# A change to a kernel

A Trainium2 kernel in Tile for eight cores. Each change is traced through the code before it is run; then its result is given, and at the end why.

## The inputs

From the reference program:

~~~python
kernel_name = 'mk_seq_preln_d1_jaxref_r8_fae5c9'
_drawn_inputs = setup_float32
def setup_float32(seed: int=0):
    np.random.seed(seed)
    _w = jnp.asarray
    def _L0_attn_setup():
        import math
        import jax, jax.numpy as jnp
        import numpy as np
        B, T, D = (2, 256, 256)
        H = 16
        HD = D // H
        key = jax.random.key(0)
        k1, k2, k3 = jax.random.split(key, 3)
        x = jax.random.normal(k1, (B, T, D), dtype=jnp.float32)
        w_attn = jax.random.normal(k2, (D, 3 * D), dtype=jnp.float32) * (1.0 / math.sqrt(D))
        w_proj = jax.random.normal(k3, (D, D), dtype=jnp.float32) * (1.0 / math.sqrt(D))
        return {'x': x, 'w_attn': w_attn, 'w_proj': w_proj}
    _L0_attn_in = _L0_attn_setup()
    def _L0_ffn_setup():
        import jax, jax.numpy as jnp
        import numpy as np
        from jax import lax
        H = 256
        I = 128
        E = 32
        K = 4
        SH_I = 256
        EPS = 1e-06
        def _rmsnorm(x, w, eps=EPS):
            var = jnp.mean(jnp.square(x.astype(jnp.float32)), axis=-1, keepdims=True)
            return (x * lax.rsqrt(var + eps)).astype(x.dtype) * w
        key = jax.random.key(0)
        ks = jax.random.split(key, 8)
        s = lambda d: 1.0 / np.sqrt(d)
        return {'x': jax.random.normal(ks[0], (2, 256, H), jnp.float32), 'norm_w': jnp.ones((H,), jnp.float32), 'router_w': jax.random.normal(ks[1], (E, H), jnp.float32) * s(H), 'w1': jax.random.normal(ks[2], (E, H, 2 * I), jnp.float32) * s(H), 'w2': jax.random.normal(ks[3], (E, I, H), jnp.float32) * s(I), 'sg': jax.random.normal(ks[4], (H, SH_I), jnp.float32) * s(H), 'su': jax.random.normal(ks[5], (H, SH_I), jnp.float32) * s(H), 'sd': jax.random.normal(ks[6], (SH_I, H), jnp.float32) * s(SH_I)}
    _L0_ffn_in = _L0_ffn_setup()
    _d = {'L0_attn_x': _L0_attn_in['x'], 'L0_attn_w_attn': _L0_attn_in['w_attn'], 'L0_attn_w_proj': _L0_attn_in['w_proj'], 'L0_ffn_norm_w': _L0_ffn_in['norm_w'], 'L0_ffn_router_w': _L0_ffn_in['router_w'], 'L0_ffn_w1': _L0_ffn_in['w1'], 'L0_ffn_w2': _L0_ffn_in['w2'], 'L0_ffn_sg': _L0_ffn_in['sg'], 'L0_ffn_su': _L0_ffn_in['su'], 'L0_ffn_sd': _L0_ffn_in['sd']}
    _x0 = _d['L0_attn_x']
    _d['L0_attn_x'] = jax.random.normal(jax.random.fold_in(jax.random.key(0), 1), (1, 1024, 256), dtype=_x0.dtype)
    del _x0
    return _d
def setup_float32(seed=0):
    import zlib
    import numpy as np
    out = dict(_drawn_inputs(seed))
    spreads = {'L0_ffn_norm_w': (1.0, 0.2)}
    factors = {}
    for name, (base, spread) in spreads.items():
        noise = np.random.default_rng([zlib.crc32(name.encode()), seed]).standard_normal(out[name].shape)
        drawn = base * np.exp(spread * noise) if base else spread * noise
        out[name] = jnp.asarray(drawn.astype(out[name].dtype))
    for name, factor in factors.items():
        out[name] = (out[name] * factor).astype(out[name].dtype)
    return out
def setup_inputs():
    return {k: jnp.asarray(v).astype(jnp.bfloat16) for k, v in setup_float32(0).items()}
~~~

## The kernel

This version passes the check below.

~~~python
from concourse import mybir
import concourse.bass as bass
ACT = mybir.ActivationFunctionType
ALU = mybir.AluOpType
BF = mybir.dt.bfloat16
F32 = mybir.dt.float32
G8 = [list(range(8))]
E = 32
def input_shard_spec():
    return {"L0_attn_x": (None, ("core_a", "core_b", "hbm"), None)}
def kernel(tc, ins, outs):
    nc = tc.nc
    x, wat, wpr = ins["L0_attn_x"], ins["L0_attn_w_attn"], ins["L0_attn_w_proj"]
    out = outs[0]
    PE, DVE, POOL, SP = mybir.EngineType.PE, mybir.EngineType.DVE, mybir.EngineType.Pool, mybir.EngineType.SP
    ACTE = mybir.EngineType.Activation
    from contextlib import ExitStack
    with ExitStack() as es:
        cst = es.enter_context(tc.sbuf_pool(name="cst", bufs=1))
        wk = es.enter_context(tc.sbuf_pool(name="wk", bufs=1))
        rot = es.enter_context(tc.sbuf_pool(name="rot", bufs=3))
        pbig = es.enter_context(tc.psum_pool(name="pbig", bufs=2))
        pms = es.enter_context(tc.psum_pool(name="pms", bufs=1))
        pacc = es.enter_context(tc.psum_pool(name="pacc", bufs=1))
        es.enter_context(tc.manual_schedule(engines={PE, DVE, POOL, ACTE, SP}))
        xs = cst.tile([128, 256], BF, name="xs")
        nc.sync.dma_start(out=xs[:], in_=x[0])
        watt = cst.tile([128, 2, 768], BF, name="watt")
        nc.scalar.dma_start(out=watt[:], in_=wat[:, :].rearrange("(k p) c -> p k c", p=128))
        rws = cst.tile([E, 256], BF, name="rws")
        nc.sync.dma_start(out=rws[:], in_=ins["L0_ffn_router_w"][:, :])
        nw = cst.tile([128, 2], BF, name="nw")
        nc.sync.dma_start(out=nw[:], in_=ins["L0_ffn_norm_w"][:].rearrange("(k p) -> p k", p=128))
        wpro = cst.tile([128, 2, 256], BF, name="wpro")
        nc.sync.dma_start(out=wpro[:], in_=wpr[:, :].rearrange("(k p) c -> p k c", p=128))
        wd = []
        def wload(o, i, after=None):
            d = nc.sync.dma_start(out=o, in_=i)
            if after is None and len(wd) >= 11:
                after = wd[-4]
            if after is not None:
                tc.add_manual_dep(d.ins, after.ins.name, mybir.DependencyInfo(
                    mybir.DependencyClass.Sync, mybir.DependencyReason.DATA), reason="pace")
            wd.append(d)
        w1 = cst.tile([128, E + 2, 2, 256], BF, name="w1")
        w2 = cst.tile([128, E + 2, 256], BF, name="w2")
        sg = ins["L0_ffn_sg"][:, :].rearrange("(k p) (s c) -> p s k c", p=128, s=2)
        su = ins["L0_ffn_su"][:, :].rearrange("(k p) (s c) -> p s k c", p=128, s=2)
        for s in range(2):
            wload(w1[:, s, :, 0:128], sg[:, s])
            wload(w1[:, s, :, 128:256], su[:, s])
        w1v = ins["L0_ffn_w1"][:, :, :].rearrange("e (k p) c -> p e k c", p=128)
        w2v = ins["L0_ffn_w2"][:, :, :].rearrange("e p c -> p e c")
        wload(w1[:, 2:4], w1v[:, 0:2])
        wload(w2[:, 0:2, :], ins["L0_ffn_sd"][:, :].rearrange("(s p) c -> p s c", p=128))
        wload(w1[:, 4:6], w1v[:, 2:4])
        wsrc = cst.tile([128, 512], BF, name="wsrc")
        nc.vector.memset(wsrc[:], 0.0)
        wps = pacc.tile([128, 512], F32, name="wps", tag="macc")
        def warm_pe(n):
            for _ in range(n):
                nc.tensor.matmul(wps[:], wsrc[:, 0:128], wsrc[:], start=True, stop=True)
        warm_pe(8)
        ident = cst.tile([128, 128], BF, name="ident")
        nc.gpsimd.memset(ident[:], 0.0)
        nc.gpsimd.affine_select(out=ident[:], in_=ident[:], pattern=[[-1, 128]], compare_op=ALU.not_equal,
                                fill=1.0, base=0, channel_multiplier=1)
        mhalf = cst.tile([128, 1], F32, name="mhalf")
        nc.gpsimd.memset(mhalf[:], -0.5)
        cmask = cst.tile([128, 128], BF, name="cmask")
        nc.gpsimd.memset(cmask[:], 3e38)
        nc.gpsimd.affine_select(out=cmask[:], in_=cmask[:], pattern=[[1, 128]], compare_op=ALU.is_ge,
                                fill=0.0, base=0, channel_multiplier=-1)
        vaug = wk.tile([128, 8, 2, 17], BF, name="vaug")
        nc.vector.memset(vaug[:], 1.0)
        qka = wk.tile([64, 2, 8, 128], BF, name="qka")
        nc.vector.memset(qka[0:33, 1].bitcast(F32), 1.0019378662109375)
        nc.vector.memset(qka[0:33, 0], 0.0)
        warm = cst.tile([1, 1], F32, name="warm")
        nc.scalar.activation(warm[:], mhalf[0:1, :], ACT.Exp)
        def tile_on(sl, shape, dt, name):
            return wk.tile([128] + shape, dt, name=name)[sl]
        def ln_stats(src, sl, nm, mul=1.0, eps=1e-5):
            st = tile_on(sl, [6], F32, f"st{nm}")
            nc.vector.bn_stats(st, src)
            mv = tile_on(sl, [2], F32, f"mv{nm}")
            nc.vector.bn_aggr(mv, st)
            ve = tile_on(sl, [1], F32, f"ve{nm}")
            nc.vector.tensor_scalar(ve, mv[:, 1:2], mul, eps, ALU.mult, ALU.add)
            r = tile_on(sl, [1], F32, f"r{nm}")
            nc.gpsimd.tensor_tensor(r, ve, mhalf[sl, :], ALU.pow)
            return mv, r
        mv0, r0 = ln_stats(xs[:], slice(0, 128), "0")
        chunks = [(0, 4), (4, 8)]
        xrx = wk.tile([128, 256], BF, name="xrx")
        yr = [wk.tile([128, 2, 8, 16], BF, name=f"yr{ci}") for ci in range(2)]
        oc = [wk.tile([128, qb - qa, 256], BF, name=f"oc{ci}") for ci, (qa, qb) in enumerate(chunks)]
        cc = es.enter_context(tc.collective(
            replica_groups=G8, shared_outs=[qka[:], vaug[:], xrx[:]] + [t[:] for t in yr] + [t[:] for t in oc], sems=7))
        sqk, sv, sx, sy0, sy1, so0, so1 = cc.sems
        sy, so = (sy0, sy1), (so0, so1)
        inc = cc.remote_dma_broadcast_einops(xrx[:], xs[:], remote_sem=sx, rearrange="R (S i) d -> S (R i) d",
                                             sizes=dict(S=8))
        cc.wait_inc(sx, inc, acquire=[xrx[:]])
        xn = wk.tile([128, 256], BF, name="xn")
        nc.vector.tensor_scalar(xn[:], xs[:], mv0[:, 0:1], r0[:, 0:1], ALU.subtract, ALU.mult)
        xnT = wk.tile([128, 2, 128], BF, name="xnT")
        tp = pms.tile([128, 2, 128], BF, name="tp", tag="ms")
        for k in range(2):
            nc.tensor.transpose(tp[:, k, :], xn[:, k * 128:(k + 1) * 128], ident[:])
        nc.vector.tensor_copy(xnT[:], tp[:])
        qkp = [pbig.tile([128, 2, 128], F32, name=f"qkp{g}", tag="big") for g in range(2)]
        vp = pms.tile([128, 256], F32, name="vp", tag="gb")
        for g in range(2):
            for s in range(2):
                c0 = s * 256 + g * 128
                for k in range(2):
                    nc.tensor.matmul(qkp[g][:, s, :], watt[:, k, c0:c0 + 128], xnT[:, k, :], start=k == 0, stop=k == 1)
        for k in range(2):
            nc.tensor.matmul(vp[:], xnT[:, k, :], watt[:, k, 512:768], start=k == 0, stop=k == 1)
        qk = [wk.tile([128, 2, 128], BF, name=f"qk{g}") for g in range(2)]
        nc.vector.tensor_copy(qk[0][:], qkp[0][:])
        nc.scalar.copy(qk[1][:], qkp[1][:])
        vs = wk.tile([128, 256], BF, name="vs")
        evac = nc.vector.tensor_copy(vs[:], vp[:])
        wload(w2[:, 2:4], w2v[:, 0:2], after=evac)
        wload(w2[:, 4:6], w2v[:, 2:4])
        for b in range(4, E, 2):
            wload(w1[:, 2 + b:4 + b], w1v[:, b:b + 2])
            if b % 4 == 2:
                wload(w2[:, b:b + 4], w2v[:, b - 2:b + 2])
        inc = 0
        for g in range(2):
            inc += cc.remote_dma_broadcast_einops(qka[32 * g + 1:32 * g + 17], qk[g][:], remote_sem=sqk,
                                                  rearrange="R (S p) a t -> S p a R t")
        cc.wait_inc(sqk, inc, acquire=[qka[:]])
        inc = cc.remote_dma_broadcast_einops(vaug[:, :, :, 0:16], vs[:].rearrange("t (g s d) -> t g s d", g=2, s=8),
                                             remote_sem=sv, rearrange="R t g S d -> S t R g d")
        cc.wait_inc(sv, inc, acquire=[vaug[:]])
        rwT = cst.tile([128, 2, E], BF, name="rwT")
        tpr = pms.tile([128, 2, E], BF, name="tpr", tag="ms")
        for k in range(2):
            nc.tensor.transpose(tpr[:, k, :], rws[:, k * 128:(k + 1) * 128], ident[0:E, 0:E])
        nc.vector.tensor_copy(rwT[:], tpr[:])
        yps = {}
        def scores(ci, kb):
            qa, qb = chunks[ci]
            q0 = max(qa, kb)
            N = (qb - q0) * 128
            sp = pbig.tile([128, 2, 512], F32, name="sp", tag="big")
            for h in range(2):
                r = slice(32 * h, 32 * h + 17)
                nc.tensor.matmul(sp[:, h, 0:N], qka[r, 1, kb, :], qka[r, 0, q0:qb, :], start=True, stop=True)
            pt = rot.tile([128, 2, 512], BF, name="pt", tag="pt", bufs=4)
            nc.scalar.activation(pt[:, :, 0:N], sp[:, :, 0:N], ACT.Exp, scale=0.25)
            return pt
        def mask(ci, kb, pt):
            if kb >= chunks[ci][0]:
                nc.vector.tensor_tensor(pt[:, :, 0:128], pt[:, :, 0:128],
                                        cmask[:].unsqueeze(1).broadcast_to([128, 2, 128]), ALU.min)
        def values(ci, kb, pt):
            qa, qb = chunks[ci]
            q0 = max(qa, kb)
            if kb == 0:
                yps[ci] = pacc.tile([128, qb - qa, 2, 17], F32, name=f"yps{ci}", tag="yacc")
            for qt in range(q0, qb):
                for h in range(2):
                    nc.tensor.matmul(yps[ci][:, qt - qa, h, :], pt[:, h, (qt - q0) * 128:(qt - q0 + 1) * 128],
                                     vaug[:, kb, h, :], start=kb == 0 and qt == qa and h == 0, stop=kb == qt,
                                     skip_group_check=True)
        def yout(ci):
            qa, qb = chunks[ci]
            nq = qb - qa
            rec = wk.tile([128, nq, 2, 1], F32, name=f"rec{ci}")
            nc.vector.reciprocal(rec[:], yps[ci][:, :, :, 16:17])
            y = wk.tile([128, nq, 2, 16], BF, name=f"y{ci}")
            nc.vector.tensor_tensor(y[:], yps[ci][:, :, :, 0:16], rec[:].broadcast_to([128, nq, 2, 16]), ALU.mult)
            inc = 0
            for g in range(2):
                inc += cc.remote_dma_broadcast_einops(yr[ci][16 * qa:16 * qb, g], y[:, :, g, :], remote_sem=sy[ci],
                                                      rearrange="R (S i) q d -> S (q i) R d", sizes=dict(S=8))
            cc.wait_inc(sy[ci], inc, acquire=[yr[ci][:]])
        units = [(ci, kb) for ci, (qa, qb) in enumerate(chunks) for kb in range(qb)]
        st = [dict(), dict()]
        def pre(ci):
            c = st[ci]
            qa, qb = chunks[ci]
            T = (qb - qa) * 16
            sl = slice(16 * qa, 16 * qb)
            idt = ident[sl, sl]
            yT = wk.tile([128, 2, T], BF, name=f"yT{ci}")
            tp = pms.tile([128, 2, T], BF, name="tpy", tag="ms")
            for g in range(2):
                nc.tensor.transpose(tp[:, g, :], yr[ci][sl, g], idt)
            yield "T1"
            nc.vector.tensor_copy(yT[:], tp[:])
            yield "T1c"
            pp = pms.tile([128, 256], F32, name="pp", tag="ms")[sl]
            for g in range(2):
                nc.tensor.matmul(pp, yT[:, g, :], wpro[:, g, :], start=g == 0, stop=g == 1)
            x1 = tile_on(sl, [256], F32, f"x1{ci}")
            yield "T2"
            nc.vector.tensor_tensor(x1, pp, xrx[sl], ALU.add)
            s6 = tile_on(sl, [6], F32, f"s6{ci}")
            nc.vector.bn_stats(s6, x1)
            yield "x1"
            mv = tile_on(sl, [2], F32, f"mvc{ci}")
            nc.vector.bn_aggr(mv, s6)
            ve2 = tile_on(sl, [2], F32, f"ve2{ci}")
            r2 = tile_on(sl, [2], F32, f"r2{ci}")
            nc.vector.tensor_scalar(ve2[:, 0:1], mv[:, 1:2], 1.0 + 1e-6, 1e-11, ALU.mult, ALU.add)
            nc.gpsimd.tensor_tensor(r2[:, 0:1], ve2[:, 0:1], mhalf[sl, :], ALU.pow)
            nc.vector.tensor_scalar(ve2[:, 1:2], mv[:, 1:2], 1e-5, None, ALU.add)
            nc.gpsimd.tensor_tensor(r2[:, 1:2], ve2[:, 1:2], mhalf[sl, :], ALU.pow)
            yield "stats"
            h0 = tile_on(sl, [256], BF, f"h0{ci}")
            nc.vector.tensor_scalar(h0, x1, mv[:, 0:1], r2[:, 0:1], ALU.subtract, ALU.mult)
            yield "h0"
            tph = pms.tile([128, 2, T], BF, name="tph", tag="ms")
            for k in range(2):
                nc.tensor.transpose(tph[:, k, :], h0[:, k * 128:(k + 1) * 128], idt)
            yield "T3"
            hT = c["hT"] = wk.tile([128, 2, T], BF, name=f"hT{ci}")
            nc.vector.tensor_tensor(hT[:], tph[:], nw[:].unsqueeze(2).broadcast_to([128, 2, T]), ALU.mult)
            yield "hT"
            lp = pms.tile([128, E], F32, name="lp", tag="ms")[sl]
            for k in range(2):
                nc.tensor.matmul(lp, hT[:, k, :], rwT[:, k, :], start=k == 0, stop=k == 1)
            yield "router"
            top = tile_on(sl, [8], F32, f"top{ci}")
            nc.vector.max(top, lp)
            nm = tile_on(sl, [1], F32, f"nm{ci}")
            nc.vector.tensor_scalar(nm, top[:, 0:1], -1.0, None, ALU.mult)
            ex = tile_on(sl, [E], F32, f"ex{ci}")
            nc.scalar.activation(ex, lp, ACT.Exp, bias=nm[:, 0:1])
            yield "ex"
            gs = tile_on(sl, [1], F32, f"gs{ci}")
            gm = tile_on(sl, [E], F32, f"gm{ci}")
            nc.vector.scalar_tensor_tensor(gm, lp, top[:, 3:4], ex, ALU.is_ge, ALU.mult, accum_out=gs)
            gr = tile_on(sl, [1], F32, f"gr{ci}")
            nc.vector.reciprocal(gr, gs)
            gt = tile_on(sl, [E], BF, f"gt{ci}")
            nc.vector.tensor_scalar(gt, gm, gr[:, 0:1], 0.5, ALU.mult, ALU.mult)
            yield "gt"
            tg = pms.tile([E, T], BF, name="tg", tag="ms")
            nc.tensor.transpose(tg[:], gt, idt)
            yield "T5"
            gT = c["gT"] = wk.tile([E, T], BF, name=f"gT{ci}")
            nc.vector.tensor_copy(gT[:], tg[:])
            yield "gT"
            res = c["res"] = tile_on(sl, [256], F32, f"res{ci}")
            nc.gpsimd.tensor_scalar(res, x1, mv[:, 0:1], r2[:, 1:2], ALU.subtract, ALU.mult)
            nc.gpsimd.tensor_tensor(res, res, x1, ALU.add)
            yield "res"
        GE = 8
        groups = [(0, 2)] + [(e, min(GE, E + 2 - e)) for e in range(2, E + 2, GE)]
        bufs = {}
        def moe_up(g):
            ci, gi = seq[g]
            e, n = groups[gi]
            gu = pbig.tile([128, 2, GE, 64], F32, name="gu", tag="big")
            bufs[g] = dict(gu=gu)
            for s in range(2):
                for j in range(n):
                    for k in range(2):
                        nc.tensor.matmul(gu[:, s, j, :], w1[:, e + j, k, s * 128:(s + 1) * 128], st[ci]["hT"][:, k, :],
                                         start=k == 0, stop=k == 1)
        def moe_tanh(g):
            n, b = groups[seq[g][1]][1], bufs[g]
            b["th"] = rot.tile([128, GE, 64], BF, name="th", tag="th")
            nc.scalar.activation(b["th"][:, 0:n], b["gu"][:, 0, 0:n], ACT.Tanh, scale=0.5)
            b["u"] = rot.tile([128, GE, 64], BF, name="u", tag="u")
            nc.scalar.copy(b["u"][:, 0:n], b["gu"][:, 1, 0:n])
        def moe_silu(g):
            n, b = groups[seq[g][1]][1], bufs[g]
            b["a"] = rot.tile([128, GE, 64], BF, name="a", tag="a")
            nc.vector.scalar_tensor_tensor(b["a"][:, 0:n], b["th"][:, 0:n], 1.0, b["gu"][:, 0, 0:n], ALU.add, ALU.mult)
        def moe_gates(g):
            ci, gi = seq[g]
            e, n = groups[gi]
            b = bufs[g]
            gb = b["gb"] = pms.tile([128, GE, 64], F32, name="gb", tag="gb")
            for j in range(n):
                nc.tensor.matmul(gb[:, j, :], ident[0:E, e - 2 + j:e - 1 + j].broadcast_to([E, 128]), st[ci]["gT"][:],
                                 start=True, stop=True)
        def moe_gcopy(g):
            n, b = groups[seq[g][1]][1], bufs[g]
            b["gbs"] = rot.tile([128, GE, 64], BF, name="gbs", tag="gbs")
            nc.scalar.copy(b["gbs"][:, 0:n], b["gb"][:, 0:n])
        def moe_mul(g):
            gi = seq[g][1]
            n, b = groups[gi][1], bufs[g]
            a, u = b["a"][:, 0:n], b["u"][:, 0:n]
            if gi == 0:
                nc.vector.scalar_tensor_tensor(a, a, 0.5, u, ALU.mult, ALU.mult)
            else:
                nc.vector.tensor_tensor(a, a, u, ALU.mult)
                nc.vector.tensor_tensor(a, a, b["gbs"][:, 0:n], ALU.mult)
        def moe_down(g):
            ci, gi = seq[g]
            a = bufs[g]["a"]
            c = st[ci]
            e, n = groups[gi]
            if gi == 0:
                c["yacc"] = pacc.tile([128, 2, 64], F32, name=f"yacc{ci}", tag="macc")
            for j in range(n):
                for d in range(2):
                    nc.tensor.matmul(c["yacc"][:, d, :], w2[:, e + j, d * 128:(d + 1) * 128], a[:, j, :],
                                     start=e + j == 0 and d == 0, stop=e + j == E + 1, skip_group_check=True)
        def fin(ci):
            c = st[ci]
            qa, qb = chunks[ci]
            nq = qb - qa
            T = nq * 16
            sl = slice(16 * qa, 16 * qb)
            yT2 = wk.tile([128, 2, T], BF, name=f"yT2{ci}")
            nc.vector.tensor_copy(yT2[:], c["yacc"][:])
            tpo = pms.tile([128, 256], BF, name="tpo", tag="ms")[sl]
            for d in range(2):
                nc.tensor.transpose(tpo[:, d * 128:(d + 1) * 128], yT2[:, d, :], ident[:])
            o = tile_on(sl, [256], BF, f"o{ci}")
            nc.vector.tensor_tensor(o, tpo, c["res"], ALU.add)
            inc = cc.remote_dma_broadcast_einops(oc[ci][:], o, remote_sem=so[ci],
                                                 repeat="R (q i) d -> S (R i) q d", sizes=dict(q=nq))
            cc.wait_inc(so[ci], inc, acquire=[oc[ci][:]])
            nc.sync.dma_start(out=out[0, qa * 128:qb * 128, :].rearrange("(q p) d -> p q d", p=128), in_=oc[ci][:])
        ng = len(groups)
        seq = [(ci, gi) for ci in range(2) for gi in range(ng)]
        moe_ops = dict(u=moe_up, t=moe_tanh, s=moe_silu, g=moe_gates, c=moe_gcopy, m=moe_mul, d=moe_down)
        pts = {}
        preA = pre(0)
        preB = pre(1)
        def run(words):
            for w in words.split():
                if w[0] in "SMV" and w[1] in "AB" and w[2:].isdigit():
                    u = ("AB".index(w[1]), int(w[2:]))
                    if w[0] == "S":
                        pts[u] = scores(*u)
                    elif w[0] == "M":
                        mask(*u, pts[u])
                    else:
                        values(*u, pts.pop(u))
                elif w == "yA":
                    yout(0)
                elif w == "yB":
                    yout(1)
                elif w[:2] in ("a:", "b:"):
                    got = next(preA if w[0] == "a" else preB)
                    assert got == w[2:], (got, w)
                elif w[:2] == "fi":
                    fin("AB".index(w[3]))
                elif w[:1] in moe_ops and w[1:].isdigit():
                    moe_ops[w[:1]](int(w[1:]))
                else:
                    assert w[:4] == "warm", w
                    warm_pe(int(w[4:]))
        run("""SA0 SA1 MA0 MA1 SA2 VA0 MA2 SA3 VA1 MA3 SB0 VA2 VA3 yA SB1 SB2 VB0 SB3 VB1 a:T1 a:T1c SB4 a:T2 VB2 a:x1
               SB5 VB3 a:stats MB4 SB6 VB4 MB5 SB7 VB5 MB6 VB6 a:h0 a:T3 MB7 a:hT VB7 a:router u0 yB a:ex t0
               s0 a:gt m0 u1 t1 u2 a:T5 a:gT g1 s1 a:res t2 c1 b:T1 b:T1c m1
               b:T2 b:x1 b:stats d0 s2 g2 c2 m2 u3 d1 b:h0 t3
               b:T3 b:hT u4 g3 c3 s3 b:router b:ex m3 t4 b:gt
               b:T5 b:gT d2 g4 c4 s4 m4
               u5 t5 d3 s5 m5 u6 t6 g6 c6 s6 d4 finA m6 b:res
               u7 t7 d5 g7 c7 s7 m7 u8 t8 d6 g8 c8 s8 m8 u9 t9 d7 g9 c9 s9 m9 d8 d9
               finB""")
~~~

## The check

Each version is built for the chip and then run in the instruction-level simulator with its race detector on. The run must end, and the outputs must be finite and agree with the reference within bounds. A version can fail by a data race, a semaphore race, a deadlock, NaN or inf, wrong values, a read of memory that it has not written, or a refusal by the build. The simulator fills memory that was never written with NaN and refuses most reads of bytes that still belong to an earlier tile. Tile gives a tile its slot at its first write; tiles of one tag take their slots in the order in which the code first writes them, while other ready work may be reordered; a deadlock over slots is found when the kernel is built. The race detector takes semaphore waits and drains, with what follows from them, as order. Queue order serves between TensorE's matmuls and transposes, except in the row-tile case below; on another engine it does not order a compute instruction's write after an earlier compute instruction's read, whatever the distance. It also counts as data races, when nothing orders them, two engines on one PSUM bank and 32-partition quadrant, reads included; two matmuls from different row tiles of one tiling mode into one bank and quadrant; and two Pool instructions in which different Q7 cores both read or both write the same 16 partitions, the cores being counted from each operand's start partition. A wait on an engine's compute instruction covers its earlier compute instructions. Most reads of SBUF or PSUM bytes last written under another tensor's name are refused, padding included.

## Change 1, to the kernel above

~~~diff
--- before.py
+++ after.py
@@ -143,7 +143,7 @@
             nc.tensor.transpose(tpr[:, k, :], rws[:, k * 128:(k + 1) * 128], ident[0:E, 0:E])
         nc.vector.tensor_copy(rwT[:], tpr[:])
         yps = {}
-        def scores(ci, kb):
+        def scores(ci, kb, pt=None):
             qa, qb = chunks[ci]
             q0 = max(qa, kb)
             N = (qb - q0) * 128
@@ -151,7 +151,8 @@
             for h in range(2):
                 r = slice(32 * h, 32 * h + 17)
                 nc.tensor.matmul(sp[:, h, 0:N], qka[r, 1, kb, :], qka[r, 0, q0:qb, :], start=True, stop=True)
-            pt = rot.tile([128, 2, 512], BF, name="pt", tag="pt", bufs=4)
+            if pt is None:
+                pt = rot.tile([128, 2, 512], BF, name="pt", tag="pt", bufs=6)
             nc.scalar.activation(pt[:, :, 0:N], sp[:, :, 0:N], ACT.Exp, scale=0.25)
             return pt
         def mask(ci, kb, pt):
@@ -161,7 +162,7 @@
         def values(ci, kb, pt):
             qa, qb = chunks[ci]
             q0 = max(qa, kb)
-            if kb == 0:
+            if kb == 0 and ci not in yps:
                 yps[ci] = pacc.tile([128, qb - qa, 2, 17], F32, name=f"yps{ci}", tag="yacc")
             for qt in range(q0, qb):
                 for h in range(2):
@@ -180,6 +181,70 @@
                 inc += cc.remote_dma_broadcast_einops(yr[ci][16 * qa:16 * qb, g], y[:, :, g, :], remote_sem=sy[ci],
                                                       rearrange="R (S i) q d -> S (q i) R d", sizes=dict(S=8))
             cc.wait_inc(sy[ci], inc, acquire=[yr[ci][:]])
+        hsel = cst.tile([64, 1], BF, name="hsel")
+        def guard(step):
+            c = gd
+            if step == 0:
+                nc.gpsimd.memset(hsel[:], 1.0)
+                sq = c["sq"] = wk.tile([64, 2, 8, 128], BF, name="sq")
+                nc.vector.tensor_tensor(sq[0:49], qka[0:49], qka[0:49], ALU.mult)
+            elif step == 1:
+                nps = c["nps"] = pms.tile([128, 32], F32, name="nps", tag="ms")
+                for i in range(16):
+                    for h in range(2):
+                        r = slice(32 * h, 32 * h + 17)
+                        nc.tensor.matmul(nps[:, 2 * i + h:2 * i + h + 1], c["sq"][r, i // 8, i % 8, :], hsel[r, :],
+                                         start=True, stop=True)
+            elif step == 2:
+                red = c["red"] = wk.tile([128, 1], BF, name="red")
+                nc.vector.tensor_reduce(red[:], c["nps"][:], mybir.AxisListType.X, ALU.max)
+            elif step == 3:
+                rps = c["rps"] = pms.tile([1, 128], F32, name="rps", tag="ms")
+                nc.tensor.matmul(rps[:], c["red"][:], ident[:], start=True, stop=True)
+            elif step == 4:
+                m1 = wk.tile([1, 1], F32, name="m1")
+                nc.vector.tensor_reduce(m1[:], c["rps"][:], mybir.AxisListType.X, ALU.max)
+                fl = c["fl"] = wk.tile([1, 1], mybir.dt.int32, name="fl")
+                nc.vector.tensor_scalar(fl[:], m1[:], 280.0, None, ALU.is_gt)
+            else:
+                rv = nc.values_load(c["fl"][:], engines=[PE, DVE, POOL, ACTE], min_val=0, max_val=1)
+                with tc.If(rv > 0):
+                    shift()
+                    for u in [(0, kb) for kb in range(4)]:
+                        scores(*u, pt=allpt[u])
+                        mask(*u, allpt[u])
+                        values(*u, allpt[u])
+                    for u in list(pts):
+                        scores(*u, pt=pts[u])
+        def shift():
+            qmask = wk.tile([128, 128], F32, name="qmask")
+            nc.gpsimd.memset(qmask[:], 3e38)
+            nc.gpsimd.affine_select(out=qmask[:], in_=qmask[:], pattern=[[-1, 128]], compare_op=ALU.is_ge,
+                                    fill=-1e30, base=0, channel_multiplier=1)
+            mx = wk.tile([128, 16], F32, name="mx")
+            for h in range(2):
+                r = slice(32 * h, 32 * h + 17)
+                for qt in range(8):
+                    sp = pbig.tile([128, 2, 512], F32, name="sp", tag="big")
+                    n = qt + 1
+                    for b in range(0, n, 4):
+                        w = min(4, n - b)
+                        nc.tensor.matmul(sp[:, b // 4, 0:w * 128], qka[r, 0, qt, :], qka[r, 1, b:b + w, :],
+                                         start=True, stop=True)
+                    d = sp[:, qt // 4, (qt % 4) * 128:(qt % 4 + 1) * 128]
+                    nc.vector.tensor_tensor(d, d, qmask[:], ALU.min)
+                    nc.vector.tensor_reduce(mx[:, 8 * h + qt:8 * h + qt + 1], sp[:].rearrange("p a b -> p (a b)")[:, 0:n * 128],
+                                            mybir.AxisListType.X, ALU.max)
+            nmx = wk.tile([128, 16], BF, name="nmx")
+            nc.vector.tensor_scalar(nmx[:], mx[:], -1.0, None, ALU.mult)
+            for h in range(2):
+                sp = pbig.tile([128, 2, 512], F32, name="sp", tag="big")
+                for qt in range(8):
+                    nc.tensor.matmul(sp[32 * h:32 * h + 1, qt // 4, (qt % 4) * 128:(qt % 4 + 1) * 128],
+                                     nmx[:, 8 * h + qt:8 * h + qt + 1], ident[:], start=True, stop=True)
+                nc.vector.tensor_copy(qka[32 * h:32 * h + 1, 0, :, :],
+                                      sp[32 * h:32 * h + 1].rearrange("p a (b t) -> p (a b) t", t=128))
+        gd, allpt = {}, {}
         units = [(ci, kb) for ci, (qa, qb) in enumerate(chunks) for kb in range(qb)]
         st = [dict(), dict()]
         def pre(ci):
@@ -335,11 +400,13 @@
                 if w[0] in "SMV" and w[1] in "AB" and w[2:].isdigit():
                     u = ("AB".index(w[1]), int(w[2:]))
                     if w[0] == "S":
-                        pts[u] = scores(*u)
+                        pts[u] = allpt[u] = scores(*u)
                     elif w[0] == "M":
                         mask(*u, pts[u])
                     else:
                         values(*u, pts.pop(u))
+                elif w[0] == "G":
+                    guard(int(w[1]))
                 elif w == "yA":
                     yout(0)
                 elif w == "yB":
@@ -354,7 +421,7 @@
                 else:
                     assert w[:4] == "warm", w
                     warm_pe(int(w[4:]))
-        run("""SA0 SA1 MA0 MA1 SA2 VA0 MA2 SA3 VA1 MA3 SB0 VA2 VA3 yA SB1 SB2 VB0 SB3 VB1 a:T1 a:T1c SB4 a:T2 VB2 a:x1
+        run("""SA0 SA1 G0 MA0 MA1 SA2 G1 G2 VA0 MA2 SA3 G3 G4 VA1 MA3 SB0 VA2 VA3 G5 yA SB1 SB2 VB0 SB3 VB1 a:T1 a:T1c SB4 a:T2 VB2 a:x1
                SB5 VB3 a:stats MB4 SB6 VB4 MB5 SB7 VB5 MB6 VB6 a:h0 a:T3 MB7 a:hT VB7 a:router u0 yB a:ex t0
                s0 a:gt m0 u1 t1 u2 a:T5 a:gT g1 s1 a:res t2 c1 b:T1 b:T1c m1
                b:T2 b:x1 b:stats d0 s2 g2 c2 m2 u3 d1 b:h0 t3
~~~

### Trace

1. Hunks in order.
- `scores` takes an optional `pt`; tag "pt" goes from 4 to 6 slots.
- `values` allocates `yps[ci]` only when it is absent (pacc tag "yacc").
- New `hsel` [64,1] BF in cst, `guard` steps 0 to 5 and `shift`. New SBUF: `sq`, `red`, `m1`, `fl`, `qmask`, `mx`, `nmx`. New PSUM: `nps` and `rps` (pms tag "ms") and `sp` tiles (pbig tag "big").
- `run` records `allpt[u]` and dispatches words G0 to G5.
- The schedule string places G0 after SA1, G1 G2 after SA2, G3 G4 after SA3, and G5 after VA3.

2. Slots of "pt". Writes run SA0, SA1, SA2, SA3, SB0, then G5, then SB1. At G5 five of six slots are taken, and the four A tiles are used again inside the `tc.If`. SB1 takes the sixth slot, and SB2 needs the slot of one of the four A tiles, whose last uses are in G5, earlier in the code. No cycle arises. The two extra slots cost 2 × 2048 = 4096 bytes per partition. The big weights are `w1` 34816 and `w2` 17408 bytes, far from 208 KiB, so no sum is needed.

3. Who wrote what `nc.vector.tensor_tensor(sq[0:49], qka[0:49], qka[0:49], ALU.mult)` reads? Rows 0 to 32 of both planes come from the two memsets. Rows 1 to 16 and 33 to 48 come from the broadcasts with g=0 and g=1 (`qka[32 * g + 1:32 * g + 17]`). Rows 0 to 48 are therefore all written under the name `qka`, and the `cc.wait_inc(sqk, ...)` acquire stands before this read. The bitcast constant 1.0019378662109375 is 0x3F803F80, two bf16 ones, so row 0 of plane 1 squares to 1. Both inputs start at partition 0, in the same quadrant. The suspicion of an unwritten row closes.

4. `hsel` is memset over all 64 rows by Pool before its reads at `hsel[r, :]` with r = 0:17 and 32:49. `sq` is read on the same row sets, both inside 0:49. No unwritten bytes are read.

5. PSUM space. pbig: [128,2,512] F32 is 4 KiB, two banks, times 2 bufs = 4 banks. pms: "ms" and "gb", one bank each. pacc: "macc" and "yacc", one each. The total is 8 banks. `nps` [128,32] F32 is 128 bytes and `rps` [1,128] is 512 bytes, both inside the one "ms" bank. The tag order is `tp`, `tpr`, `nps`, `rps`, then `pre`'s tiles; each is read by DVE before the next is first written. No slot deadlock follows.

6. G1's matmuls. The loop has 16 trips of i with h = 0, 1:
`nc.tensor.matmul(nps[:, 2 * i + h:2 * i + h + 1], c["sq"][r, i // 8, i % 8, :], hsel[r, :], start=True, stop=True)`.
- i=0, h=0: operand rows 0:17, row tile at 0; output column 0, 128 partitions.
- i=0, h=1: rows 32:49, row tile at 32; output column 1, the same 128 partitions.
- i=7, h=1: plane 0, tile 7, row tile 32, column 15.
- i=8, h=0: plane 1, tile 0, row tile 0, column 16.
- i=15, h=1: row tile 32, column 31.
All 32 outputs sit in bytes 0 to 127 of one bank, in all four quadrants.

7. Question: does queue order on TensorE protect these? K=17 occupies one 32-row group, so h=0 and h=1 are different row tiles of one tiling mode. The Trainium skill's PSUM page says that two TensorE writes from different row tiles of one mode into one bank and quadrant raise a collision, with silently wrong sums at 1 or 2 columns, and that software must synchronise them. The TensorE page says that matmuls in distinct row groups run concurrently. The check names this pair as a data race and exempts it from queue order.

8. Does anything between consecutive matmuls order them? In G1 there is only the double loop; no other engine touches `nps` until G2's `tensor_reduce`. The h=1 matmul of trip i neither reads nor waits on the h=0 result. Different columns do not help, since the rule goes by bank and quadrant. Nor are separate tiles used: contrast `scores`, where `sp[:, h, 0:N]` has h stepping 512 fp32 = 2048 bytes, so each row tile has its own bank. Here the step over h is 4 bytes. The pair stays unordered.

9. Is this code reached? G1 is outside any `tc.If` and runs on every core in every run, 16 h=0/h=1 pairs plus 15 crossings from trip i to i+1. The simulator meets it before G5's branch. It does not depend on data.

10. Remaining places. G2 reduces `nps` by max into bf16 `red`; max adds nothing up, though a builder check on bf16 output cannot be ruled out from the printed lines. G3 has K=128 and output [1,128], legal. G4 writes an int32 flag from a comparison, legal on VectorE. `fl` is loaded on PE, DVE, Pool and ACT; the branch body has no SP work.

11. Inside the If, `shift` takes one `sp` per (h, qt), and every matmul writing one `sp` there has the same row tile: `r` is fixed by h, and the final loop has K=128. The pairing of step 6 does not recur there. `d` is in-place PSUM with an SBUF second input, so only one input is from PSUM. The recomputed `values` for kb=0 restarts the group with `start` at qt=qa, h=0, and `yps[0]` is reused, as `ci not in yps` is false. These look consistent, and the branch is conditional in any case.

12. Weighing: spaces, slots and first writes hold. The unconditional fault is `nps`: row tiles 0 and 32 writing the same bank and quadrants with only queue order between them. A build refusal over the register load, the branch or the bf16 reduction is a lesser possibility that no printed line establishes. The forecast is a data race reported at G1.

Verdict before the run: it fails with a data race (chance of passing: 5 in 100).

### Result

The version failed with a data race.

~~~text
concourse.bass_interp.WorkerRaceCondition: Worker process crashed during simulation: 1 (exit code 1), 2 (exit code 1), 3 (exit code 1), 4 (exit code 1), 5 (exit code 1), 6 (exit code 1), 7 (exit code 1), 8 (exit code 1)
Worker 1 raised bass_rust.PsumBankConflict: PSUM bank conflict (core 0): PE WRITE(nps_259) and the earlier PE WRITE(nps_259) both use PSUM bank 4, partitions 0-31, and nothing orders them: the earlier instruction is PE instruction #58 and engine PE is only synchronized with PE instructions through #48. PSUM collision: two Tensor Engine matmuls from different row tiles (stationary operands at SBUF partitions 0 and 32, tiling mode 32x128) write the same PSUM bank quadrant (partitions 0-127 and 0-127) without ordering. The PE array runs different row tiles of one tiling mode concurrently; on trn2 [cut]
Prior Instruction I-260 :  PE Matmult wait:S[Pool_88]>=7 out=[dt.float32@nps_259_set:[[32, 128], [1, 1]]] in=[dt.bfloat16@hsel_238_set:[[1, 17], [1, 1]], dt.bfloat16@sq_250_set:[[2048, 17], [1, 128]]] start_tensor_calc=True stop_tensor_calc=True tile_size=(32, 128) tile_position=(0, 0) ldweights=False  layer=timed_kernel
Current Instruction I-261 :  PE Matmult out=[dt.float32@nps_259_set+1:[[32, 128], [1, 1]]] in=[dt.bfloat16@hsel_238_set+32:[[1, 17], [1, 1]], dt.bfloat16@sq_250_set+65536:[[2048, 17], [1, 128]]] start_tensor_calc=True stop_tensor_calc=True tile_size=(32, 128) tile_position=(32, 0) ldweights=False  layer=timed_kernel
Prior Instruction Traceback:
File "kernel.py", line 424, in kernel
run("""SA0 SA1 G0 MA0 MA1 SA2 G1 G2 VA0 MA2 SA3 G3 G4 VA1 MA3 SB0 VA2 VA3 G5 yA SB1 SB2 VB0 SB3 VB1 a:T1 a:T1c SB4 a:T2 VB2 a:x1
File "kernel.py", line 409, in run
guard(int(w[1]))
File "kernel.py", line 196, in guard
nc.tensor.matmul(nps[:, 2 * i + h:2 * i + h + 1], c["
~~~

## Trying a fix

Steps 6 to 8 found it: I-260 and I-261 are the h=0 and h=1 matmuls of `i` = 0, tile positions (0, 0) and (32, 0), both writing `nps_259` in bank 4. A repair needs one row tile per bank; a two-column selector supplies it without another bank.

~~~diff
--- before.py
+++ after.py
@@ -182,9 +182,11 @@
                                                       rearrange="R (S i) q d -> S (q i) R d", sizes=dict(S=8))
             cc.wait_inc(sy[ci], inc, acquire=[yr[ci][:]])
-        hsel = cst.tile([64, 1], BF, name="hsel")
+        hsel = cst.tile([64, 2], BF, name="hsel")
         def guard(step):
             c = gd
             if step == 0:
-                nc.gpsimd.memset(hsel[:], 1.0)
+                nc.vector.memset(hsel[:], 0.0)
+                nc.vector.memset(hsel[0:17, 0:1], 1.0)
+                nc.vector.memset(hsel[32:49, 1:2], 1.0)
                 sq = c["sq"] = wk.tile([64, 2, 8, 128], BF, name="sq")
                 nc.vector.tensor_tensor(sq[0:49], qka[0:49], qka[0:49], ALU.mult)
@@ -192,8 +194,6 @@
                 nps = c["nps"] = pms.tile([128, 32], F32, name="nps", tag="ms")
                 for i in range(16):
-                    for h in range(2):
-                        r = slice(32 * h, 32 * h + 17)
-                        nc.tensor.matmul(nps[:, 2 * i + h:2 * i + h + 1], c["sq"][r, i // 8, i % 8, :], hsel[r, :],
-                                         start=True, stop=True)
+                    nc.tensor.matmul(nps[:, 2 * i:2 * i + 2], c["sq"][0:49, i // 8, i % 8, :], hsel[0:49, :],
+                                     start=True, stop=True)
             elif step == 2:
                 red = c["red"] = wk.tile([128, 1], BF, name="red")
~~~

Sixteen matmuls with K=49 all start at partition 0, so one row tile writes `nps`. Rows 17 to 31 of `sq` hold finite memset squares and meet zeros in both columns; the 32 norms keep their places. The memsets sit on VectorE, so no Pool cores overlap. PSUM stays at 8 banks. The main risk is a fault hidden until now in G2 to G5, above all the register load and `tc.If`, which the first run never reached. Chance of passing: 72 in 100.

The patched version passed the check.

The pass confirms that nothing in the patched version leaves `nps` open to the race, and that G2 to G5 run without a fault on these inputs; the patched version was not run on a chip. Whether the `tc.If` branch ran is not shown. The patch cures the fault: one matmul per `i` writes both columns from one row tile. "A repair needs one row tile per bank" is too strong: a wait between them would also do.

## Why change 1 failed

Queue order does not serve across row tiles of one tiling mode that write one bank and quadrant, by the check and by the Trainium skill's page on PSUM. Before the change, `scores` alternated the same two row tiles safely, because each h of `sp[:, h, 0:N]` has its own 2 KiB bank.

On a chip the values in `nps` could be wrong: that page reports silently wrong sums at 1-2 fp32 columns per matmul, and each output here was one column.

The trace in hindsight. Steps 6 to 8 decided it and hold; step 9 adds that the code runs unconditionally.

Step 11 holds on the row tiles: with K=128 the final loop's matmuls share one row position, and the `32 * h` where their outputs start is a column position, with each h in its own `sp`.

Step 10's doubt about a bf16 max is settled: `red` is unchanged in the patched version, which builds and passes. The same holds for step 12's doubt about a build refusal over the register load or the branch. Whether the `tc.If` branch ran is not shown, so its body is shown to build and no more.

To carry over. When a change adds matmuls on a slice such as `32 * h` of the contraction partitions, check that outputs from different row tiles of one tiling mode fall in different PSUM banks or quadrants, or that a wait or an explicit drain separates them; different columns of one bank do not.
